# A change to a kernel

A Trainium2 kernel in raw Bass for eight cores. Each change is traced through the code before it is run; then its result is given, and at the end why.

## The inputs

From the reference program:

~~~python
kernel_name = 'mk_recurrent_d1_jaxref_1024_8ab2b6'
def setup_inputs(seed: int = 0):
    np.random.seed(seed)
    _w = jnp.asarray
    def _L0_attn_setup():
        import jax, jax.numpy as jnp
        import numpy as np
        D_MODEL = 1024
        NUM_HEADS = 16
        D_K = D_MODEL // NUM_HEADS
        ROPE_THETA = 10000.0
        def _apply_rope(t):
            S, dk = (t.shape[-2], t.shape[-1])
            inv_freq = 1.0 / ROPE_THETA ** (jnp.arange(0, dk, 2) / dk)
            angles = jnp.outer(jnp.arange(S), inv_freq)
            cos = jnp.repeat(jnp.cos(angles), 2, axis=-1).astype(t.dtype)
            sin = jnp.repeat(jnp.sin(angles), 2, axis=-1).astype(t.dtype)
            t_even = t[..., 0::2]
            t_odd = t[..., 1::2]
            t_rot = jnp.stack([-t_odd, t_even], axis=-1).reshape(t.shape)
            return t * cos + t_rot * sin
        key = jax.random.key(seed)
        kx, kq, kk, kv, ko = jax.random.split(key, 5)
        B, S = (4, 2048)
        std = (2.0 / (D_MODEL + D_MODEL)) ** 0.5
        def w(k):
            return jax.random.truncated_normal(k, -3.0, 3.0, (D_MODEL, D_MODEL), jnp.float32) * std
        return {'x': jax.random.normal(kx, (B, S, D_MODEL), jnp.float32), 'Wq': w(kq), 'Wk': w(kk), 'Wv': w(kv), 'Wo': w(ko)}
    _L0_attn_in = _L0_attn_setup()
    def _L0_ffn_setup():
        import jax, jax.numpy as jnp
        import numpy as np
        B, S, H, F, G = (8, 2048, 1024, 4096, 128)
        EPS = 1e-05
        def _dequant(q, scales, g):
            K, N = q.shape
            w = (q.astype(jnp.float32) - 128.0).reshape(K // g, g, N) * scales[:, None, :]
            return w.reshape(K, N)
        key = jax.random.key(seed)
        ks = jax.random.split(key, 8)
        x = jax.random.normal(ks[0], (B, S, H), dtype=jnp.float32)
        ln_gamma = jnp.ones((H,), jnp.float32)
        ln_beta = jnp.zeros((H,), jnp.float32)
        fc1_q = jax.random.randint(ks[1], (H, F), 0, 256, dtype=jnp.int32)
        fc2_q = jax.random.randint(ks[2], (F, H), 0, 256, dtype=jnp.int32)
        fc1_scales = jax.random.uniform(ks[3], (H // G, F), jnp.float32) * 0.02 + 0.001
        fc2_scales = jax.random.uniform(ks[4], (F // G, H), jnp.float32) * 0.02 + 0.001
        fc1_bias = jax.random.normal(ks[5], (F,), jnp.float32) * 0.02
        fc2_bias = jax.random.normal(ks[6], (H,), jnp.float32) * 0.02
        return {'x': x, 'ln_gamma': ln_gamma, 'ln_beta': ln_beta, 'fc1_q': fc1_q, 'fc1_scales': fc1_scales, 'fc1_bias': fc1_bias, 'fc2_q': fc2_q, 'fc2_scales': fc2_scales, 'fc2_bias': fc2_bias}
    _L0_ffn_in = _L0_ffn_setup()
    _d = {
        "L0_attn_x": _L0_attn_in["x"],
        "L0_attn_Wq": _L0_attn_in["Wq"],
        "L0_attn_Wk": _L0_attn_in["Wk"],
        "L0_attn_Wv": _L0_attn_in["Wv"],
        "L0_attn_Wo": _L0_attn_in["Wo"],
        "L0_ffn_ln_gamma": _L0_ffn_in["ln_gamma"],
        "L0_ffn_ln_beta": _L0_ffn_in["ln_beta"],
        "L0_ffn_fc1_q": _L0_ffn_in["fc1_q"],
        "L0_ffn_fc1_scales": _L0_ffn_in["fc1_scales"],
        "L0_ffn_fc1_bias": _L0_ffn_in["fc1_bias"],
        "L0_ffn_fc2_q": _L0_ffn_in["fc2_q"],
        "L0_ffn_fc2_scales": _L0_ffn_in["fc2_scales"],
        "L0_ffn_fc2_bias": _L0_ffn_in["fc2_bias"],
    }
    _x0 = _d["L0_attn_x"]
    _d["L0_attn_x"] = jax.random.normal(jax.random.fold_in(jax.random.key(seed), 1), (8, 2048, 1024), dtype=_x0.dtype)
    del _x0
    return _d
~~~

## The kernel

This version passes the check below. Parts that the changes do not touch are left out, as marked.

~~~python
import numpy as np
import ml_dtypes
from contextlib import ExitStack
import concourse.bass as bass
import concourse.mybir as mybir
from concourse.bass_utils import run_bass_kernel_spmd
F32 = mybir.dt.float32
BF16 = mybir.dt.bfloat16
I32 = mybir.dt.int32
AF = mybir.ActivationFunctionType
ALU = mybir.AluOpType
AX = mybir.AxisListType
S = 2048
D = 1024
H = 16
DK = 64
F = 4096
NT = S // 128
NCH = D // 128
NFC = F // 128
NP = H // 2
EPS = 1e-5
LN8 = float(np.log(0.125))
BASE = 16896
TOP = 229344
class Eng:
    def __init__(self, sem):
        self.sem = sem
        self.n = 0
        self.items = []
        self.seen = {}
    def do(self, fn):
        self.items.append(fn)
    def tick(self, fn):
        self.n += 1
        self.items.append(lambda e: fn(e).then_inc(self.sem, 1))
        return (self.sem, self.n)
    def wait(self, *toks):
        for tok in toks:
            if tok is None:
                continue
            sem, v = tok
            if self.seen.get(sem.num, 0) >= v:
                continue
            self.seen[sem.num] = v
            self.items.append(lambda e, sem=sem, v=v: e.wait_ge(sem, v))
    def dma(self, slot, out, in_):
        slot.n += 16
        self.items.append(lambda e: e.dma_start(out=out, in_=in_).then_inc(slot.sem, 16))
        return (slot.sem, slot.n)
class Slot:
    def __init__(self, sem):
        self.sem = sem
        self.n = 0
def fap(t, dims, offset=0):
    return bass.AP(t, offset, [[t.shape[1], 128]] + [list(d) for d in dims])
def build_nc():
    nc = bass.Bass("TRN2", target_bir_lowering=False)
    nc.sbuf_base = TOP
    x_d = nc.dram_tensor("x", [S, D], F32, kind="ExternalInput")
    wq_d = nc.dram_tensor("wq", [NP * 128, D], F32, kind="ExternalInput")
    wk_d = nc.dram_tensor("wk", [NP * 128, D], F32, kind="ExternalInput")
    wv_d = nc.dram_tensor("wv", [D, D], F32, kind="ExternalInput")
    wo_d = nc.dram_tensor("wo", [D, D], F32, kind="ExternalInput")
    gam_d = nc.dram_tensor("ln_gamma", [128, NCH], F32, kind="ExternalInput")
    bet_d = nc.dram_tensor("ln_beta", [128, NCH], F32, kind="ExternalInput")
    q1_d = nc.dram_tensor("fc1_q", [NFC * 128, D], I32, kind="ExternalInput")
    s1_d = nc.dram_tensor("fc1_scales", [NFC, D], F32, kind="ExternalInput")
    b1_d = nc.dram_tensor("fc1_bias", [128, NFC], F32, kind="ExternalInput")
    q2_d = nc.dram_tensor("fc2_q", [F, D], I32, kind="ExternalInput")
    s2_d = nc.dram_tensor("fc2_scales", [NFC, D], F32, kind="ExternalInput")
    b2_d = nc.dram_tensor("fc2_bias", [D], F32, kind="ExternalInput")
    ang_d = nc.dram_tensor("angles", [96, S], F32, kind="ExternalInput")
    idn_d = nc.dram_tensor("ident", [128, 128], F32, kind="ExternalInput")
    msk_d = nc.dram_tensor("cmask", [128, 128], F32, kind="ExternalInput")
    out_d = nc.dram_tensor("out", [S, D], F32, kind="ExternalOutput")
    y_d = nc.dram_tensor("y_spill", [8 * 128, NFC * 256], BF16, kind="Internal")
    w1_d = nc.dram_tensor("w1_deq", [NFC * 128, D], BF16, kind="Internal")
    w2_d = nc.dram_tensor("w2_deq", [F, D], BF16, kind="Internal")
    g2_d = nc.dram_tensor("g2_row", [16, 128], F32, kind="Internal")
    def at(name, cols, dt, off):
        return nc.alloc_sbuf_tensor_at(name, [128, cols], dt, offset=off).ap().tensor
    pos = [BASE]
    def const(name, cols, dt, size):
        off = pos[0]
        pos[0] += (cols * size + 31) // 32 * 32
        return at(name, cols, dt, off)
    gam = const("gam", NCH, F32, 4)
    bet = const("bet", NCH, F32, 4)
    b1 = const("b1", NFC, F32, 4)
    b2h = const("b2h", D, F32, 4)
    idn = const("idn", 128, BF16, 2)
# ... lines 93 to 96 left out
    ones_row = const("ones_row", 128, BF16, 2)
    mv = const("mv", 2 * NT, F32, 4)
    bst = const("bst", 24, F32, 4)
    r1 = const("r1", NT, F32, 4)
    lnv = const("lnv", NT, F32, 4)
    nb = const("nb", NT, F32, 4)
    g2t = const("g2t", NT, F32, 4)
    g2b = const("g2b", 128, F32, 4)
    eps = const("eps", 1, F32, 4)
# ... lines 106 to 113 left out
    def region(size):
        off = pos[0]
        pos[0] += size
        assert pos[0] <= TOP, pos[0]
        return off
    RA, RB, RC = region(32768), region(32768), region(32768)
    RD = region(16384)
    RE = region(20480)
    RF = region(12288)
    RG = region(18432)
    RH = region(8192)
    RI = region(8192)
    RK = region(20480)
    xn = at("xn", NCH * S, BF16, RA)
    v_tm = at("v_tm", NT * D, BF16, RB)
    o_fm = at("o_fm", NP * S, BF16, RC)
    qb = [[at(f"qk{i}{j}", S, BF16, RD + 8192 * i + 4096 * j) for j in range(2)] for i in range(2)]
# ... lines 131 to 154 left out
    wo = at("wo_sb", NCH * D, BF16, RG)
    ybuf = [at("ybuf0", NFC * 256, BF16, RK), at("ybuf1", NFC * 256, BF16, RA),
            at("ybuf2", NFC * 256, BF16, RA + 16384)]
    xt = [at(f"xt{i}", D, F32, RI + 4096 * i) for i in range(2)]
    tf = [at(f"tf{i}", D, F32, RH + 4096 * i) for i in range(2)]
    with ExitStack() as es:
        def sem(name):
            return es.enter_context(nc.semaphore(name))
        PE, VE, SC, GP, SP = (Eng(sem(n)) for n in ("cPE", "cVE", "cSC", "cGP", "cSP"))
        def slot(name):
            return Slot(sem(name))
        ps = [es.enter_context(nc.psum_tensor(f"ps{i}", [128, 1024], F32)) for i in range(4)]
        fb = [ps[3][:, 0:512], ps[3][:, 512:1024]]
        sl_c, sl_cp, sl_cm = slot("sC"), slot("sCP"), slot("sCM")
        sl_x = [slot(f"sX{i}") for i in range(8)]
# ... lines 170 to 188 left out
        def later(n, fn):
            put_off.append((now[0] + n, fn))
        def step():
            now[0] += 1
            heavy[0] = False
            due = [p for p in put_off if p[0] <= now[0]]
            for p in due:
                put_off.remove(p)
            for p in due:
                p[1]()
# ... lines 199 to 210 left out
        def load_wqk(m, wait=None):
            GP.wait(wait)
            GP.dma(sl_w[m % 2], wqk[m % 2][0][:], wq_d[128 * m:128 * (m + 1), :])
            return GP.dma(sl_w[m % 2], wqk[m % 2][1][:], wk_d[128 * m:128 * (m + 1), :])
# ... lines 215 to 217 left out
        def load_x(t):
            if t >= 5:
                SP.wait(t_xn[t - 5])
            t_x[t] = SP.dma(sl_x[t % 8], xbuf[t % 8][:], x_d[128 * t:128 * (t + 1), :])
# ... lines 222 to 234 left out
        def norm(t):
            xb, xo = xbuf[t % 8], xnb[t % 2]
            VE.wait(t_r1[t])
            tok = VE.tick(lambda e: e.tensor_scalar(
                nb[:, t:t + 1], mv[:, 2 * t:2 * t + 1], r1[:, t:t + 1], -1.0, ALU.mult, ALU.mult))
            SC.wait(tok, t_T.get(t - 2))
            t_xn[t] = SC.tick(lambda e: e.activation(
                xo[:], xb[:], AF.Identity, bias=nb[:, t:t + 1], scale=r1[:, t:t + 1]))
        def transp(t):
            xo = xnb[t % 2]
            pt = fb[t % 2].bitcast(BF16)
            PE.wait(t_xn[t], t_idn, t_ev.get(t - 2))
            for fc in range(NCH):
                fn = (lambda fc: lambda e: e.transpose(
                    pt[:, 128 * fc:128 * (fc + 1)], xo[:, 128 * fc:128 * (fc + 1)], idn[:]))(fc)
                if fc < NCH - 1:
                    PE.do(fn)
                else:
                    t_T[t] = PE.tick(fn)
        def to_xn(t):
            pt = fb[t % 2].bitcast(BF16)
            SC.wait(t_T[t])
            t_ev[t] = SC.tick(lambda e: e.activation(
                fap(xn, [[S, NCH], [1, 128]], offset=128 * t),
                pt.rearrange("p (a b) -> p a b", b=128), AF.Copy))
# ... lines 260 to 267 left out
        def take_bank():
            b = f_next[0] % 2
            f_next[0] += 1
            PE.wait(f_free[b])
            return b
        def side_bank():
            b = f_next[0] % 2
            PE.wait(f_free[b])
            return b
        def unit(m, j, tg, bank=None, free=None):
            state = {}
            def one(fc):
# ... lines 280 to 299 left out
                t_unit[(m, j, tg)] = tok
                VE.wait(tok, t_rope.get((m - 1, j)))
                t_raw[(m, j, tg)] = VE.tick(lambda e: e.tensor_copy(raw[j][:, 512 * tg:512 * (tg + 1)], p))
                if bank is None:
# ... lines 304 to 313 left out
        def load_wv(p):
            t_wv[p] = GP.dma(sl_wv[p], fap(wv[p], [[256, NCH], [1, 256]]),
                             bass.AP(wv_d, 256 * p, [[D, 128], [128 * D, NCH], [1, 256]]))
        def v_unit(p, t2, bank=None, free=None, put=None):
# ... lines 318 to 340 left out
                def out():
                    VE.wait(tok)
                    t_v[(p, t2)] = VE.tick(lambda e: e.tensor_copy(
                        fap(v_tm, [[D, 2], [1, 256]], offset=2 * D * t2 + 256 * p),
                        z.rearrange("p (a b) -> p a b", b=256)))
                    if bank is None:
                        f_free[state["b"]] = t_v[(p, t2)]
# ... lines 348 to 352 left out
        def swap(m, j):
            GP.wait(t_raw[(m, j, 3)], t_rope.get((m - 1, j)))
            for a, b in ((0, 32), (32, 0), (64, 96), (96, 64)):
                t_swap[(m, j)] = GP.dma(sl_sw[j], swp[j][a:a + 32, :], raw[j][b:b + 32, :])
        def square(m, j):
            VE.wait(t_raw[(m, j, 3)], t_sqf[0])
            t_sq[(m, j)] = VE.tick(lambda e: e.tensor_mul(sq[:], raw[j][:], raw[j][:]))
        def norm_mm(m, j):
            b = side_bank()
            src = sqb if (m, j) == (0, 1) else sq
            PE.wait(t_sq[(m, j)], t_gp0)
            for tg in range(4):
                fn = (lambda tg: lambda e: e.matmul(
                    ps[3][32 * tg:32 * (tg + 1), 512 * b:512 * (b + 1)], hsel[:],
                    src[:, 512 * tg:512 * (tg + 1)], start=True, stop=True,
                    tile_position=(0, 32 * tg), skip_group_check=True))(tg)
                if tg < 3:
                    PE.do(fn)
                else:
                    tok = PE.tick(fn)
            if src is sq:
                t_sqf[0] = tok
            VE.wait(tok)
            if j == 0:
                VE.wait(t_trn.get(m - 1))
            t_nm[(m, j)] = VE.tick(lambda e: e.reduce_max(nm[:, j:j + 1], fb[b], axis=AX.X))
            f_free[b] = t_nm[(m, j)]
        def bound_rows(m):
            b = side_bank()
            PE.wait(t_nm[(m, 0)], t_nm[(m, 1)], t_c)
            PE.do(lambda e: e.transpose(ps[3][0:1, 512 * b:512 * b + 128], nm[:, 0:1], idn_f[:]))
            tok = PE.tick(lambda e: e.transpose(ps[3][0:1, 512 * b + 128:512 * b + 256], nm[:, 1:2], idn_f[:]))
            t_trn[m] = tok
            VE.wait(tok)
            tok = VE.tick(lambda e: e.reduce_max(
                nm2[0:1, 0:2], ps[3][0:1, 512 * b:512 * b + 256].rearrange("p (a b) -> p a b", b=128), axis=AX.X))
            f_free[b] = tok
            VE.wait(tok)
            tok = VE.tick(lambda e: e.tensor_scalar(
                nm2[0:1, 2:3], nm2[0:1, 0:1], nm2[0:1, 1:2], 1e-18, ALU.mult, ALU.max))
            SC.wait(tok, t_gp0)
            tok = SC.tick(lambda e: e.activation(nm2[0:1, 3:4], nm2[0:1, 2:3], AF.Ln))
            SC.wait(tok)
            tok = SC.tick(lambda e: e.activation(nm2[0:1, 2:3], nm2[0:1, 3:4], AF.Exp, scale=0.5,
                                                 bias=ln8[0:1, 0:1]))
            VE.wait(tok)
            t_stb[m] = VE.tick(lambda e: e.tensor_scalar(
                stb[0:1, 0:1], nm2[0:1, 2:3], 1.0, -1.0, ALU.add, ALU.mult))
        def bound_bc(m):
            b = side_bank()
            PE.wait(t_stb[m])
            tok = PE.tick(lambda e: e.matmul(fb[b][:, 0:1], ones_row[0:1, :], stb[0:1, 0:1], start=True, stop=True))
            VE.wait(tok)
            t_neg[m] = VE.tick(lambda e: e.tensor_copy(negub[:, m:m + 1], fb[b][:, 0:1]))
            f_free[b] = t_neg[m]
        def rope(m, j):
            def by_sin():
                heavy[0] = True
                VE.wait(t_swap[(m, j)], t_cos)
                VE.do(lambda e: e.tensor_mul(swp[j][:], swp[j][:], sin_t[:]))
            def by_cos():
                heavy[0] = True
                tok = VE.tick(lambda e: e.tensor_mul(raw[j][:], raw[j][:], cos_t[:]))
                later(max(1, 1 + 20 * (m - 1) - now[0]), lambda: add(tok))
            def add(tok):
                heavy[0] = True
                VE.wait(tok, t_last_s.get(m - 2))
                t_rope[(m, j)] = VE.tick(lambda e: e.tensor_add(qb[m % 2][j][:], raw[j][:], swp[j][:]))
            by_sin()
            later(1, by_cos)
        t_s7, t_sq7, t_rope7, t_neg7, t_nm7, t_stb7 = {}, {}, {}, {}, {}, {}
        def quarter7(j, tg):
            lo, hi = 512 * tg, 512 * (tg + 1)
            GP.wait(t_raw[(NP - 1, j, tg)], t_rope[(NP - 2, j)])
            for a, b in ((0, 32), (32, 0), (64, 96), (96, 64)):
                t_s7[tg] = GP.dma(sl_s7[tg], swp[j][a:a + 32, lo:hi], raw[j][b:b + 32, lo:hi])
            VE.wait(t_sqf[0], t_raw[(NP - 1, j, tg)])
            t_sq7[(tg, j)] = VE.tick(lambda e: e.tensor_mul(
                sq[:, 512 * j:512 * (j + 1)], raw[j][:, lo:hi], raw[j][:, lo:hi]))
            if j == 1:
                later(3, lambda: products7(tg))
        def products7(tg):
            heavy[0] = True
            lo, hi = 512 * tg, 512 * (tg + 1)
            VE.wait(t_s7[tg], t_last_s[NP - 3])
            toks = []
            for j in range(2):
                VE.do((lambda j: lambda e: e.tensor_mul(swp[j][:, lo:hi], swp[j][:, lo:hi], sin_t[:, lo:hi]))(j))
                toks.append(VE.tick((lambda j: lambda e: e.tensor_mul(
                    raw[j][:, lo:hi], raw[j][:, lo:hi], cos_t[:, lo:hi]))(j)))
            for j in range(2):
                VE.wait(toks[j])
                t_rope7[tg] = VE.tick((lambda j: lambda e: e.tensor_add(
                    qb[(NP - 1) % 2][j][:, lo:hi], raw[j][:, lo:hi], swp[j][:, lo:hi]))(j))
            t_rope[(NP - 1, 1)] = t_rope7[tg]
        def norm7(tg):
            b = side_bank()
            PE.wait(t_sq7[(tg, 0)], t_sq7[(tg, 1)])
            for j in range(2):
                fn = (lambda j: lambda e: e.matmul(
                    ps[3][32 * j:32 * (j + 1), 512 * b:512 * (b + 1)], hsel[:], sq[:, 512 * j:512 * (j + 1)],
                    start=True, stop=True, tile_position=(0, 32 * j), skip_group_check=True))(j)
                if j == 0:
# ... lines 456 to 458 left out
            VE.wait(t_sqf[0])
            t_nm7[tg] = VE.tick(lambda e: e.reduce_max(nm7[0:64, tg:tg + 1], ps[3][0:64, 512 * b:512 * (b + 1)],
                                                       axis=AX.X))
            f_free[b] = t_nm7[tg]
        def rows7(tg):
            b = side_bank()
            PE.wait(t_nm7[tg])
            tok = PE.tick(lambda e: e.transpose(ps[3][0:1, 512 * b:512 * b + 64], nm7[0:64, tg:tg + 1],
                                                idn_f[0:64, 0:64]))
            VE.wait(tok)
            new = run7[0:1, 0:2] if tg == 0 else run7[0:1, 2:4]
            tok = VE.tick(lambda e: e.reduce_max(
                new, ps[3][0:1, 512 * b:512 * b + 64].rearrange("p (a b) -> p a b", b=32), axis=AX.X))
            f_free[b] = tok
            VE.wait(tok)
# ... lines 474 to 476 left out
            tok = VE.tick(lambda e: e.tensor_scalar(
                nm2[0:1, 2:3], run7[0:1, 0:1], run7[0:1, 1:2], 1e-18, ALU.mult, ALU.max))
            SC.wait(tok)
            tok = SC.tick(lambda e: e.activation(nm2[0:1, 3:4], nm2[0:1, 2:3], AF.Ln))
# ... lines 481 to 484 left out
            t_stb7[tg] = VE.tick(lambda e: e.tensor_scalar(
                stb[0:1, 0:1], nm2[0:1, 2:3], 1.0, -1.0, ALU.add, ALU.mult))
        def bc7(tg):
            b = side_bank()
            PE.wait(t_stb7[tg])
            tok = PE.tick(lambda e: e.matmul(fb[b][:, 0:1], ones_row[0:1, :], stb[0:1, 0:1], start=True, stop=True))
            VE.wait(tok)
            t_neg7[tg] = VE.tick(lambda e: e.tensor_copy(negub7[:, tg:tg + 1], fb[b][:, 0:1]))
            f_free[b] = t_neg7[tg]
# ... lines 494 to 503 left out
        def qk0(j, tg):
            p = ps[2][:, 512 * j:512 * (j + 1)]
            PE.wait(t_wqk[0], t_ev[4 * tg + 3], t_raw.get((0, j, tg - 1)))
            for fc in range(NCH):
                fn = (lambda fc: lambda e: e.matmul(
                    p, wqk[0][j][:, 128 * fc:128 * (fc + 1)], xn[:, S * fc + 512 * tg:S * fc + 512 * (tg + 1)],
                    start=(fc == 0), stop=(fc == NCH - 1)))(fc)
                if fc < NCH - 1:
                    PE.do(fn)
                else:
                    tok = PE.tick(fn)
            t_unit[(0, j, tg)] = tok
        def raw0(j, tg):
            VE.wait(t_unit[(0, j, tg)])
            t_raw[(0, j, tg)] = VE.tick(lambda e: e.tensor_copy(
                raw[j][:, 512 * tg:512 * (tg + 1)], ps[2][:, 512 * j:512 * (j + 1)]))
            GP.wait(t_raw[(0, j, tg)])
            for a, b in ((0, 32), (32, 0), (64, 96), (96, 64)):
                t_s0[tg] = GP.dma(sl_s0[tg], swp[j][a:a + 32, 512 * tg:512 * (tg + 1)],
                                  raw[j][b:b + 32, 512 * tg:512 * (tg + 1)])
        t_rope0 = {}
        def square0(tg):
            lo, hi = 512 * tg, 512 * (tg + 1)
            for j in range(2):
                dst = (sq, sqb)[j]
                VE.wait(t_raw[(0, j, tg)])
                t_sq[(0, j)] = VE.tick((lambda j, dst: lambda e: e.tensor_mul(
                    dst[:, lo:hi], raw[j][:, lo:hi], raw[j][:, lo:hi]))(j, dst))
        def rope0(tg):
            lo, hi = 512 * tg, 512 * (tg + 1)
            VE.wait(t_s0[tg], t_cos)
            toks = []
            for j in range(2):
                VE.do((lambda j: lambda e: e.tensor_mul(swp[j][:, lo:hi], swp[j][:, lo:hi], sin_t[:, lo:hi]))(j))
                toks.append(VE.tick((lambda j: lambda e: e.tensor_mul(
                    raw[j][:, lo:hi], raw[j][:, lo:hi], cos_t[:, lo:hi]))(j)))
            for j in range(2):
                VE.wait(toks[j])
                t_rope[(0, j)] = VE.tick((lambda j: lambda e: e.tensor_add(
                    qb[0][j][:, lo:hi], raw[j][:, lo:hi], swp[j][:, lo:hi]))(j))
            t_rope0[tg] = t_rope[(0, 1)]
        def v0(t2, put):
            for _, fn in v_unit(0, t2, bank=ps[t2 % 2][:, 0:512], free=t_v.get((0, t2 - 2)), put=put):
                fn()
        for t in range(NT + 2):
            if t < NT:
                stats(t)
            if 1 <= t <= NT:
                norm(t - 1)
                transp(t - 1)
            if 5 <= t + 4 < NT:
                load_x(t + 4)
            if t >= 2:
                to_xn(t - 2)
            if t == 12:
                GP.wait(t_x[12])
                load_wv(1)
                t_wqk[1] = load_wqk(1)
            if t == 10:
                for dst, src in load_c:
                    t_c = SP.dma(sl_c, dst[:], src)
            if t == 6:
                SC.wait(t_th)
                t_sin = SC.tick(lambda e: e.activation(wave[0:96, :], ang[0:96, :], AF.Sin))
                GP.wait(t_sin)
                for r in range(0, 128, 32):
                    k = 32 if r % 64 == 0 else 64
                    GP.dma(sl_tw, cos_t[r:r + 32, :], wave[0:32, :])
                    t_cos = GP.dma(sl_tw, sin_t[r:r + 32, :], wave[k:k + 32, :])
            tg, k = divmod(t - 5, 4)
            if 0 <= tg < 3:
                if k < 2:
                    qk0(k, tg)
                    later(2, (lambda k, tg: lambda: raw0(k, tg))(k, tg))
                else:
                    v0(2 * tg + k - 2, lambda out: later(2, out))
                if k == 3:
                    later(3, (lambda tg: lambda: square0(tg))(tg))
                    later(3 if tg > 0 else 5, (lambda tg: lambda: rope0(tg))(tg))
            step()
        while put_off:
            step()
        for j in range(2):
            qk0(j, 3)
        for k in range(2):
            v0(6 + k, lambda out: later(1, out))
        for j in range(2):
            raw0(j, 3)
        square0(3)
        step()
        for b in range(2):
            f_free[b] = t_ev[NT - 2 + b]
        now[0] = 0
        t_g2t = [None]
        def g2_chain():
            VE.wait(t_c, t_r1[NT - 1])
            tok = VE.tick(lambda e: e.tensor_mul(g2t[:], r1[:], r1[:]))
            VE.wait(tok)
            tok = VE.tick(lambda e: e.tensor_mul(g2t[:], g2t[:], fap(mv, [[2, NT]], offset=1)))
            SC.wait(tok)
            tok = SC.tick(lambda e: e.activation(lnv[:], g2t[:], AF.Ln, bias=eps[:, 0:1]))
            SC.wait(tok)
            tok = SC.tick(lambda e: e.activation(g2t[:], lnv[:], AF.Exp, scale=-0.5))
            t_g2t[0] = tok
            VE.do(lambda e: e.tensor_scalar_mul(b2h[:], b2h[:], 0.5))
        def g2_row():
            b = side_bank()
            PE.wait(t_g2t[0], t_c)
            tok = PE.tick(lambda e: e.transpose(ps[3][0:16, 512 * b:512 * b + 128], g2t[:, 0:16], idn_f[:]))
            VE.wait(tok)
            tok = VE.tick(lambda e: e.tensor_copy(g2b[0:16, :], ps[3][0:16, 512 * b:512 * b + 128]))
            f_free[b] = tok
            SP.wait(tok)
            t_row[0] = SP.dma(sl_g, g2_d[:], g2b[0:16, :])
        g2_chain()
        order = [("v", 1, range(0, 4)), ("q", 1, None), ("q", 2, None), ("v", 1, range(4, 6)),
                 ("q", 3, None), ("v", 1, range(6, 8)), ("q", 4, None), ("v", 2, range(0, 6)),
                 ("q", 5, None), ("v", 2, range(6, 8)), ("q", 6, None),
                 ("v", 3, range(0, 6)), ("t", 0, None), ("t", 1, None),
                 ("t", 2, None), ("v", 3, range(6, 8)), ("t", 3, None)]
        extra = [(0.0, (1.0, lambda: norm_mm(0, 0))), (4.0, (1.0, lambda: norm_mm(0, 1))),
                 (9.0, (0.2, lambda: bound_rows(0))), (20.0, (0.1, lambda: bound_bc(0))),
                 (44.0, (0.1, lambda: g2_row()))]
        units = []
        at_pos = 0.0
        for what, m, part in order:
            if what == "q":
                extra.append((at_pos + 42, (1.0, (lambda m: lambda: norm_mm(m, 0))(m))))
                extra.append((at_pos + 70, (1.0, (lambda m: lambda: norm_mm(m, 1))(m))))
                extra.append((at_pos + 76, (0.2, (lambda m: lambda: bound_rows(m))(m))))
                extra.append((at_pos + 91, (0.1, (lambda m: lambda: bound_bc(m))(m))))
                for j in range(2):
                    for tg in range(4):
                        units += unit(m, j, tg)
                at_pos += 64
            elif what == "t":
                extra.append((at_pos + 22, (0.5, (lambda m: lambda: norm7(m))(m))))
                extra.append((at_pos + 31, (0.1, (lambda m: lambda: rows7(m))(m))))
                extra.append((at_pos + 46, (0.1, (lambda m: lambda: bc7(m))(m))))
                for j in range(2):
                    units += unit(NP - 1, j, m)
                at_pos += 16
            else:
                for t2 in part:
                    units += v_unit(m, t2)
                at_pos += 8 * len(part)
        extra.sort(key=lambda x: x[0])
        fill = []
        at_pos = 0.0
        while units or extra:
            if extra and (extra[0][0] <= at_pos or not units):
                if extra[0][0] > at_pos:
                    fill.append((1.0, lambda: None))
                    at_pos += 1.0
                else:
                    fill.append(extra.pop(0)[1])
            else:
                fill.append(units.pop(0))
                at_pos += fill[-1][0]
        filled = [0.0]
        def fill_to(target):
            while fill and filled[0] + 0.5 * fill[0][0] <= target:
                cost, fn = fill.pop(0)
                filled[0] += cost
                fn()
        total = sum(c for c, _ in fill)
        lead = 40.0
        fill_to(lead)
        jobs = [(0, c) for c in range(NFC)] + [(1, c) for c in range(NFC)]
        n_att = 48
        t_dl, t_dv, t_ds = {}, {}, {}
        on_set = {}
        t_free0 = [t_xn[NT - 1], t_T[NT - 1], t_T[NT - 2], t_cos]
        def dq_set(k):
            return k % 3 if k < n_att else k % 2
        def dq_load(k):
            w, c = jobs[k]
            qd, sd = ((q1_d, s1_d), (q2_d, s2_d))[w]
            i = dq_set(k)
            if i in on_set:
                SP.wait(t_dv[on_set[i]])
            else:
                SP.wait(*t_free0)
            on_set[i] = k
            SP.dma(sl_dl[i], dqi[i][:], qd[128 * c:128 * (c + 1), :])
            t_dl[k] = SP.dma(sl_dl[i], dqs[i][:], bass.AP(sd, c * D, [[0, 128], [1, D]]))
        t_dso = {}
        def dq_do(k, dst=None):
            i = dq_set(k)
            out = dqo[i][:] if dst is None else dst
            VE.wait(t_dl[k], *t_free0)
            if dst is None:
                VE.wait(t_dso.get(i))
            t_dv[k] = VE.tick(lambda e: e.scalar_tensor_tensor(
                out, dqi[i][:], -128.0, dqs[i][:], ALU.add, ALU.mult))
        def dq_store(k):
            w, c = jobs[k]
            i = dq_set(k)
            SP.wait(t_dv[k])
            t_ds[k] = SP.dma(sl_ds[i], (w1_d, w2_d)[w][128 * c:128 * (c + 1), :], dqo[i][:])
            t_dso[i] = t_ds[k]
        def dq_next(k):
            dq_do(k)
            def after():
                dq_store(k)
                if k + 3 < n_att:
                    dq_load(k + 3)
            later(1, after)
        t_s, t_p, t_pfree = {}, {}, {}
        t_bank = [None, None]
        at_next = []
        t_o = {}
        slot_of = {}
        used = [0]
        t_exp_bank = {0: None, 1: None}
        def scores(m, qg, kt):
            half = kt % 2
            off = max(0, 128 * (kt - 4 * qg))
            n = 512 - off
            z = ps[half]
            qa, ka = qb[m % 2]
            if m == 0:
                PE.wait(t_rope0[qg])
            elif m == NP - 1:
                PE.wait(t_rope7[qg])
            else:
                PE.wait(t_rope[(m, 0)], t_rope[(m, 1)])
# ... lines 731 to 745 left out
        def probs(m, qg, kt, tok):
            half = kt % 2
            off = max(0, 128 * (kt - 4 * qg))
            n = 512 - off
            z = ps[half]
            u = used[0] % 6
            used[0] += 1
            slot_of[(m, qg, kt)] = u
            p = pbuf[u]
            bias = negub7[:, qg:qg + 1] if m == NP - 1 else negub[:, m:m + 1]
            SC.wait(tok, t_neg7[qg] if m == NP - 1 else t_neg[m], t_pfree.get(u))
            tok = SC.tick(lambda e: e.activation(
                fap(p, [[512, 2], [1, n]], offset=off), fap(z, [[512, 2], [1, n]], offset=off),
# ... lines 759 to 761 left out
        def mask(m, qg, kt):
            off = 128 * (kt - 4 * qg)
            p = pbuf[slot_of[(m, qg, kt)]]
            VE.wait(t_p[(m, qg, kt)], t_msk)
            t_p[(m, qg, kt)] = VE.tick(lambda e: e.tensor_mul(
                fap(p, [[512, 2], [1, 128]], offset=off), fap(p, [[512, 2], [1, 128]], offset=off),
                fap(msk, [[0, 2], [1, 128]])))
        def values(m, qg, c):
            K = 4 * qg + 4
            PE.wait(t_v[(m // 2, c)])
            for what in range(2):
                for kt in (2 * c, 2 * c + 1):
# ... lines 774 to 776 left out
                    if kt == 0:
                        PE.wait(t_bank[what])
                    for jj in range(2):
                        at_v = 1024 * kt + 64 * (2 * m + jj)
                        w = v_tm[:, at_v:at_v + 64] if what == 0 else ones64[:]
                        fn = (lambda what, jj, kt, p, off, w: lambda e: e.matmul(
                            ps[2][64 * jj:64 * (jj + 1), 512 * what + off:512 * (what + 1)], w,
                            p[:, 512 * jj + off:512 * (jj + 1)], start=(kt == 0), stop=(kt == K - 1),
                            tile_position=(0, 64 * jj), skip_group_check=True))(what, jj, kt, p, off, w)
# ... lines 786 to 793 left out
        def group_end(m, qg, tok):
            g = 4 * m + qg
            i = g % 2
            SC.wait(tok, t_o.get(g - 2))
            t_bank[1] = SC.tick(lambda e: e.activation(linv[i][:], ps[2][:, 512:1024], AF.Ln))
            SC.wait(t_bank[1])
            t_li = SC.tick(lambda e: e.activation(linv[i][:], linv[i][:], AF.Exp, scale=-1.0))
            def scale():
                VE.wait(t_li)
                VE.wait(t_xn[NT - 1])
                if m >= 4:
                    VE.wait(t_vmm[m - 4])
                t_o[g] = VE.tick(lambda e: e.tensor_mul(
                    o_fm[:, S * m + 512 * qg:S * m + 512 * (qg + 1)], ps[2][:, 0:512], linv[i][:]))
                t_bank[0] = t_o[g]
            at_next.append(scale)
        kinds = []
# ... lines 811 to 820 left out
        def load_g2():
            GP.wait(t_row[0])
            t_g2[0] = GP.dma(sl_gr, g2_rep[:], bass.AP(g2_d, 0, [[0, 128], [1, S]]))
        def make_h(fc):
            heavy[0] = True
            VE.wait(t_g2[0], t_c, t_unit[(NP - 1, 1, 3)])
            tok = VE.tick(lambda e: e.tensor_mul(xn[:, S * fc:S * (fc + 1)], xn[:, S * fc:S * (fc + 1)], g2_rep[:]))
            later(1, lambda: shift_h(fc, tok))
        def shift_h(fc, tok):
            VE.wait(tok)
            t_h[fc] = VE.tick(lambda e: e.tensor_scalar(
                xn[:, S * fc:S * (fc + 1)], xn[:, S * fc:S * (fc + 1)], gam[:, fc:fc + 1], bet[:, fc:fc + 1],
                ALU.mult, ALU.add))
        t_w1, t_c1 = {}, {}
        def load_w1(f):
            if f < 4:
                SP.wait(t_unit[(NP - 1, 1, 3)])
            else:
                SP.wait(t_c1[f - 4])
            if f < 3:
                SP.wait(t_ds[NFC - 1], t_ds[NFC - 2], t_ds[NFC - 3])
            t_w1[f] = SP.dma(sl_w1[f % 4], w1t[f % 4][:], w1_d[128 * f:128 * (f + 1), :])
        done = 0
# ... lines 844 to 870 left out
            if c == 0 and prev:
                values(*prev)
            exps[1]()
            if s < last_fill:
                run += w
                fill_to(lead + (total - lead) * run / weight)
            else:
                fill_to(1e9)
            if c > 0:
                values(*prev)
            prev = (m, qg, c)
            if s == 100:
                load_g2()
            if ns - 11 <= s < ns - 3:
                make_h(s - ns + 11)
            if s == ns - 4:
                for f in range(3):
                    load_w1(f)
        step()
        for kt in (2 * prev[2], 2 * prev[2] + 1):
            mask(prev[0], prev[1], kt)
        values(*prev)
        for fn in at_next:
            fn()
        while done < n_att:
            dq_next(done)
            step()
            done += 1
        t_att = (PE.sem, PE.n)
        while put_off:
            step()
        t_y, t_z = {}, {}
        t_s_free, t_z_free, t_o_out, t_fin, t_xt, t_sd = {}, {}, {}, {}, {}, {}
        def load_y(g):
            i = g % 3
            if g == 0:
                SP.wait(t_dv[len(jobs) - 1], t_ys[NFC - 4])
                t_y[g] = SP.dma(sl_y[i], ybuf[i][:, 0:256 * (NFC - 3)], y_d[0:128, 0:256 * (NFC - 3)])
                return
            if g < 3:
                SP.wait(t_c1[NFC - 1])
            else:
                SP.wait(t_z[2 * (g - 3) + 1])
            SP.wait(t_ys[NFC - 1], t_ys[NFC - 2], t_ys[NFC - 3])
            t_y[g] = SP.dma(sl_y[i], ybuf[i][:], y_d[128 * g:128 * (g + 1), :])
        t_silu, t_ys = {}, {}
        ring = [ps[i][:, 512 * j:512 * (j + 1)] for i in (0, 1) for j in (0, 1)]
        t_ring = {}
        n_ring = 0
        t_w2 = None
        t_wo = None
        for f in range(NFC):
            if f + 3 < NFC:
                load_w1(f + 3)
            if f == 0:
                GP.wait(t_o[31], t_ds[n_att - 1], t_ds[n_att - 2], t_ds[n_att - 3], t_h[NCH - 1])
                SP.wait(t_att, t_ds[n_att - 1], t_ds[n_att - 2], t_ds[n_att - 3])
                VE.wait(t_att)
                for k in range(n_att, n_att + 2):
                    dq_load(k)
            if 18 <= f < 26:
                GP.wait(t_c1[f - 2])
                t_wo = GP.dma(sl_wo, wo[:, 1024 * (f - 18):1024 * (f - 17)], wo_d[128 * (f - 18):128 * (f - 17), :])
            if f < 16:
                t_w2 = SP.dma(sl_w2, w2a[:, 1024 * f:1024 * (f + 1)], w2_d[128 * f:128 * (f + 1), :])
            if 2 <= f < 18:
                k = n_att + f - 2
                dq_do(k, w2b[:, 1024 * (f - 2):1024 * (f - 1)])
                if k + 2 < len(jobs):
                    dq_load(k + 2)
            PE.wait(t_w1[f])
            for tg in range(4):
                k = n_ring % 4
                n_ring += 1
                if k in t_ring:
                    PE.wait(t_ring[k])
                elif n_ring <= 4:
                    PE.wait(t_exp_bank[k // 2])
                for fc in range(NCH):
                    if f == 0 and tg == 0:
                        PE.wait(t_h[fc])
                    fn = (lambda k, fc, f, tg: lambda e: e.matmul(
                        ring[k], w1t[f % 4][:, 128 * fc:128 * (fc + 1)],
                        xn[:, S * fc + 512 * tg:S * fc + 512 * (tg + 1)],
                        start=(fc == 0), stop=(fc == NCH - 1)))(k, fc, f, tg)
                    if fc < NCH - 1:
                        PE.do(fn)
                    else:
                        tok = PE.tick(fn)
                SC.wait(tok, t_ys.get(f - 3), t_c)
                if f < 3:
                    SC.wait(t_att)
                t_ring[k] = SC.tick((lambda k, f, tg: lambda e: e.activation(
                    yst[f % 3][:, 512 * tg:512 * (tg + 1)], ring[k], AF.Silu, bias=b1[:, f:f + 1]))(k, f, tg))
            t_c1[f] = tok
            if f == NFC - 1:
                load_y(0)
            SP.wait(t_ring[k])
            t_ys[f] = SP.dma(sl_ys[f % 3], bass.AP(y_d, 256 * f, [[NFC * 256, 128], [128 * NFC * 256, 8], [1, 256]]),
                             fap(yst[f % 3], [[256, 8], [1, 256]]))
        def load_xt(t):
            SP.wait(t_fin.get(t - 2), t_h[NCH - 1], t_rope7[3])
            t_xt[t] = SP.dma(sl_xt[t % 2], xt[t % 2][:], x_d[128 * t:128 * (t + 1), :])
        def out_proj(t):
            z = ps[2 - 2 * (t % 2)]
            PE.wait(t_wo, t_o[31], t_s_free.get(t - 2), t_bank[0], t_bank[1], t_ring[2], t_ring[3], t_ring[0], t_ring[1])
            for hf in range(2):
                for fc in range(NCH):
                    fn = (lambda hf, fc: lambda e: e.matmul(
                        z[:, 512 * hf:512 * (hf + 1)], o_fm[:, S * fc + 128 * t:S * fc + 128 * (t + 1)],
                        wo[:, 1024 * fc + 512 * hf:1024 * fc + 512 * (hf + 1)],
                        start=(fc == 0), stop=(fc == NCH - 1)))(hf, fc)
                    if (hf, fc) == (1, NCH - 1):
                        t_sd[t] = PE.tick(fn)
                    else:
                        PE.do(fn)
        def fc2(t):
            g, i = t // 2, (t // 2) % 3
            z = ps[3 - 2 * (t % 2)]
            sp = ps[2 - 2 * (t % 2)]
            PE.wait(t_y[g], t_w2, t_dv[len(jobs) - 1], t_z_free.get(t - 2), f_free[0], f_free[1])
            u = t % 2
            xx, ff = xt[u], tf[u]
            VE.wait(t_xt[t], t_o_out.get(t - 2), t_c1[NFC - 1])
            tok = VE.tick(lambda e: e.tensor_scalar(ff[:], xx[:], mv[:, 2 * t:2 * t + 1], r1[:, t:t + 1],
                                                    ALU.subtract, ALU.mult))
            VE.wait(tok)
            t_tf = VE.tick(lambda e: e.tensor_add(ff[:], ff[:], b2h[:]))
            for hf in range(2):
                lo, hi = 512 * hf, 512 * (hf + 1)
                for f in range(NFC):
                    wt = w2a if f < 16 else w2b
                    if g == 0 and f >= NFC - 3:
                        yy = yst[f % 3][:, 128 * t:128 * (t + 1)]
                    else:
                        yy = ybuf[i][:, 256 * f + 128 * (t % 2):256 * f + 128 * (t % 2) + 128]
                    fn = (lambda f, wt, lo, hi, yy: lambda e: e.matmul(
                        z[:, lo:hi], yy,
                        wt[:, 1024 * (f % 16) + lo:1024 * (f % 16) + hi],
                        start=(f == 0), stop=(f == NFC - 1)))(f, wt, lo, hi, yy)
                    if f < NFC - 1:
                        PE.do(fn)
                    else:
                        tok = PE.tick(fn)
                if hf == 1:
                    t_z[t] = tok
                VE.wait(tok, t_tf)
                tok = VE.tick((lambda lo, hi: lambda e: e.scalar_tensor_tensor(
                    ff[:, lo:hi], z[:, lo:hi], 0.5, ff[:, lo:hi], ALU.mult, ALU.add))(lo, hi))
                t_z_free[t] = tok
                SC.wait(tok)
                t_g = SC.tick((lambda lo, hi: lambda e: e.activation(ff[:, lo:hi], ff[:, lo:hi], AF.Silu))(lo, hi))
                VE.wait(t_g, t_sd[t])
                tok = VE.tick((lambda lo, hi: lambda e: e.tensor_mul(ff[:, lo:hi], ff[:, lo:hi], sp[:, lo:hi]))(lo, hi))
                t_s_free[t] = tok
                VE.wait(tok)
                tok = VE.tick((lambda lo, hi: lambda e: e.tensor_add(ff[:, lo:hi], ff[:, lo:hi], xx[:, lo:hi]))(lo, hi))
                t_fin[t] = tok
                SP.wait(tok)
                t_o_out[t] = SP.dma(sl_o[u], out_d[128 * t:128 * (t + 1), lo:hi], ff[:, lo:hi])
        load_xt(0)
        load_xt(1)
        load_y(1)
        load_y(2)
        out_proj(0)
        out_proj(1)
        for t in range(NT):
            if t >= 2:
                out_proj(t)
            fc2(t)
            if t + 2 < NT:
                load_xt(t + 2)
            if t % 2 == 1 and t // 2 + 3 < 8:
                load_y(t // 2 + 3)
        SP.wait(t_o_out[NT - 2], t_o_out[NT - 1])
        with nc.Block("main_block") as blk:
            blk.sync(lambda e: [f(e) for f in SP.items])
            blk.scalar(lambda e: [f(e) for f in SC.items])
            blk.vector(lambda e: [f(e) for f in VE.items])
            blk.tensor(lambda e: [f(e) for f in PE.items])
            blk.gpsimd(lambda e: [f(e) for f in GP.items])
    return nc
_CONST_CACHE = {}
def _constants():
    if _CONST_CACHE:
        return _CONST_CACHE
    i = np.arange(32)
    inv_freq = 10000.0 ** (-(2.0 * i) / DK)
    ang = np.outer(inv_freq, np.arange(S, dtype=np.float64))
    def wrap(a):
        a = (a + np.pi) % (2 * np.pi) - np.pi
        return np.clip(a, -3.1415925, 3.1415925).astype(np.float32)
    s = wrap(ang)
    _CONST_CACHE.update(
        angles=np.concatenate([wrap(ang + np.pi / 2), -s, s], axis=0),
        ident=np.eye(128, dtype=np.float32),
        cmask=(np.arange(128)[:, None] <= np.arange(128)[None, :]).astype(np.float32),
        wperm=np.array([64 * h + 2 * k + par for h in range(H) for par in range(2) for k in range(32)]),
    )
    return _CONST_CACHE
def kernel(L0_attn_x, L0_attn_Wq, L0_attn_Wk, L0_attn_Wv, L0_attn_Wo,
           L0_ffn_ln_gamma, L0_ffn_ln_beta, L0_ffn_fc1_q, L0_ffn_fc1_scales,
           L0_ffn_fc1_bias, L0_ffn_fc2_q, L0_ffn_fc2_scales, L0_ffn_fc2_bias):
    c = _constants()
    x = np.ascontiguousarray(np.asarray(L0_attn_x, dtype=np.float32))
    def pairs(w):
        w = np.asarray(w, np.float32)[:, c["wperm"]].reshape(NCH, 128, NP, 128)
        return np.ascontiguousarray(w.transpose(2, 1, 0, 3).reshape(NP * 128, D))
    q1 = np.asarray(L0_ffn_fc1_q, np.int32).reshape(NCH, 128, NFC, 128)
    s1 = np.asarray(L0_ffn_fc1_scales, np.float32).reshape(NCH, NFC, 128)
    shared = {
        "wq": pairs(L0_attn_Wq),
        "wk": pairs(L0_attn_Wk),
        "wv": np.ascontiguousarray(np.asarray(L0_attn_Wv, np.float32)),
        "wo": np.ascontiguousarray(np.asarray(L0_attn_Wo, np.float32)),
        "ln_gamma": np.ascontiguousarray(np.asarray(L0_ffn_ln_gamma, np.float32).reshape(NCH, 128).T),
        "ln_beta": np.ascontiguousarray(np.asarray(L0_ffn_ln_beta, np.float32).reshape(NCH, 128).T),
        "fc1_q": np.ascontiguousarray(q1.transpose(2, 1, 0, 3).reshape(NFC * 128, D)),
        "fc1_scales": np.ascontiguousarray(s1.transpose(1, 0, 2).reshape(NFC, D)),
        "fc1_bias": np.ascontiguousarray(np.asarray(L0_ffn_fc1_bias, np.float32).reshape(NFC, 128).T),
        "fc2_q": np.ascontiguousarray(np.asarray(L0_ffn_fc2_q, np.int32)),
        "fc2_scales": np.ascontiguousarray(np.asarray(L0_ffn_fc2_scales, np.float32)),
        "fc2_bias": np.ascontiguousarray(np.asarray(L0_ffn_fc2_bias, np.float32)),
        "angles": c["angles"], "ident": c["ident"], "cmask": c["cmask"],
    }
    in_maps = [dict(shared, x=np.ascontiguousarray(x[b])) for b in range(8)]
    nc = build_nc()
    res = run_bass_kernel_spmd(nc, in_maps, core_ids=list(range(8)))
    return np.stack([res.results[b]["out"] for b in range(8)], axis=0)
~~~

## The check

Each version is built for the chip and then run in the instruction-level simulator with its race detector on. The run must end, and the outputs must be finite and agree with the reference within bounds. A version can fail by a data race, a semaphore race, a deadlock, NaN or inf, wrong values, a read of memory that it has not written, or a refusal by the build. The simulator fills memory that was never written with NaN and refuses most reads of bytes that still belong to an earlier tile.

## Change 1, to the kernel above

~~~diff
--- before.py
+++ after.py
@@ -621,8 +621,8 @@
                  ("q", 5, None), ("v", 2, range(6, 8)), ("q", 6, None),
                  ("v", 3, range(0, 6)), ("t", 0, None), ("t", 1, None),
                  ("t", 2, None), ("v", 3, range(6, 8)), ("t", 3, None)]
-        extra = [(0.0, (1.0, lambda: norm_mm(0, 0))), (4.0, (1.0, lambda: norm_mm(0, 1))),
-                 (9.0, (0.2, lambda: bound_rows(0))), (20.0, (0.1, lambda: bound_bc(0))),
+        extra = [(0.0, (1.0, lambda: norm_mm(0, 0))), (7.0, (1.0, lambda: norm_mm(0, 1))),
+                 (17.0, (0.2, lambda: bound_rows(0))), (30.0, (0.1, lambda: bound_bc(0))),
                  (44.0, (0.1, lambda: g2_row()))]
         units = []
         at_pos = 0.0
@@ -973,7 +973,9 @@
             t_xt[t] = SP.dma(sl_xt[t % 2], xt[t % 2][:], x_d[128 * t:128 * (t + 1), :])
         def out_proj(t):
             z = ps[2 - 2 * (t % 2)]
-            PE.wait(t_wo, t_o[31], t_s_free.get(t - 2), t_bank[0], t_bank[1], t_ring[2], t_ring[3], t_ring[0], t_ring[1])
+            PE.wait(t_wo, t_o[31], t_s_free.get(t - 2), t_bank[0], t_bank[1])
+            if t == 1:
+                PE.wait(t_ring[0], t_ring[1], t_ring[2], t_ring[3])
             for hf in range(2):
                 for fc in range(NCH):
                     fn = (lambda hf, fc: lambda e: e.matmul(
@@ -996,8 +998,8 @@
                                                     ALU.subtract, ALU.mult))
             VE.wait(tok)
             t_tf = VE.tick(lambda e: e.tensor_add(ff[:], ff[:], b2h[:]))
-            for hf in range(2):
-                lo, hi = 512 * hf, 512 * (hf + 1)
+            parts = [(0, 512), (512, 768), (768, 1024)] if t == NT - 1 else [(0, 512), (512, 1024)]
+            for lo, hi in parts:
                 for f in range(NFC):
                     wt = w2a if f < 16 else w2b
                     if g == 0 and f >= NFC - 3:
@@ -1012,7 +1014,7 @@
                         PE.do(fn)
                     else:
                         tok = PE.tick(fn)
-                if hf == 1:
+                if hi == 1024:
                     t_z[t] = tok
                 VE.wait(tok, t_tf)
                 tok = VE.tick((lambda lo, hi: lambda e: e.scalar_tensor_tensor(
~~~

### Trace

1. The hunks, in order.
 - Hunk 1: three positions in `extra` move. `norm_mm(0, 1)` goes 4.0 → 7.0, `bound_rows(0)` 9.0 → 17.0, `bound_bc(0)` 20.0 → 30.0. They touch the `fb` banks (the two halves of `ps[3]`), `nm`, `nm2`, `stb` and `negub[:, 0:1]`.
 - Hunk 2: `out_proj` waits on `t_ring[0..3]` only when `t == 1`. It touches `ps[0]`, `ps[1]`, `ps[2]` and, indirectly, `yst`.
 - Hunk 3: for `t == NT - 1` the second output half of `fc2` is split into columns 512:768 and 768:1024 of `ps[1]`.
 - Hunk 4: `t_z[t]` is recorded when `hi == 1024`.

2. Hunk 1, order of building. Is `t_neg[0]` set before `probs(0, ...)` reads it? `lead = 40.0` and `fill_to(lead)` run before the attention loop. Before position 30, `fill` holds 30 of unit cost plus 1.0 + 1.0 + 0.2, so `bound_bc(0)` starts near `filled[0]` = 32.2, and 32.2 + 0.05 <= 40. The token exists. The order norm(0,0), norm(0,1), rows, bc is kept, so the `t_nm`, `t_stb` lookups succeed. The next extras for m = 1 start at 32 + 42 = 74, so `nm`, `nm2` and `stb` are not reused early.

3. Hunk 1, banks. `norm_mm(0, 0)` at 0 takes bank 0 with `f_next[0]` = 0. The first v unit then takes bank 0 after `f_free[0]`. At 7 the unit in progress (0 to 8) holds bank 0 and `f_next[0]` is 1, so `side_bank` gives bank 1. At 17 the third unit (16 to 24) holds bank 0 and the side bank is 1, last used by the second unit. At 30 the fourth unit holds bank 1 and the side bank is 0. Each `side_bank` waits on `f_free[b]`, and the v unit sets `f_free[state["b"]] = t_v[(p, t2)]` in `out`. When `out` is called is partly left out, yet the old position 9 sat in the same relation to the unit before it. Position 17 is one past the second unit's end at 16, as 9 was one past 8.

4. Hunk 1, source data. `norm_mm(0, 1)` reads `sqb`, whose address is left out. `PE.wait(t_sq[(m, j)], t_gp0)` orders the write before the read. The read is still inside the lead, before attention is emitted, and the first exponentials wait on `t_neg[0]`, which follows from this read. Nothing printed opens a new overwrite. `t_sqf[0]` is set only by `sq` sources and is untouched.

5. Hunk 2, `out_proj(0)`. It writes `z = ps[2]`. The ring is `ps[0]` and `ps[1]` only, from `ring = [ps[i][:, ...] for i in (0, 1) ...]`. The last readers of `ps[2]` are `t_o[31]` on VectorE and the `Ln` of `t_bank[1]` on ScalarE; both are still waited on. The Silu reads of `ps[0]` and `ps[1]` may overlap with it, in other banks.

6. Hunk 2, `out_proj(1)` and what leans on it. It writes `ps[0]` (rings 0 and 1) after waits on all four ring tokens. The tail calls `out_proj(0)`, `out_proj(1)`, then `fc2(0)`, so `fc2(1)` writing `ps[1]` (rings 2 and 3) is emitted later on the same TensorE queue. Is the read of `yst[f % 3]` for f = 29..31 in `fc2(0)` now unordered? Its own wait list lacks the ring tokens, and `t_y[0]` does not cover the last Silu of f = 31. But the wait in `out_proj(1)` stands ahead of it in the TensorE stream, and `t_ring[3]` is the last Silu of f = 31. That closes it. For t >= 2, `seen` would have dropped the waits anyway.

7. Hunk 2, `wo` and `o_fm`. `t_wo` and `t_o[31]` remain in the list for t = 0. No operand of `out_proj(0)` comes from the last Silu.

8. Hunk 3, t = 0 to 14. `parts` is [(0, 512), (512, 1024)], the old loop. Each part fills one whole bank: 512 × 4 = 2048 bytes.

9. Hunk 3, t = 15. `u` = 1, `z = ps[1]`, `sp = ps[0]`. Part A, columns 0:512, is bank 0 of `ps[1]`. Part B, columns 512:768, is bytes 2048 to 3071. Part C, columns 768:1024, is bytes 3072 to 4095. B and C are both in the second 2 KiB bank, on all 128 partitions. Each matmul output is 256 columns and legal in size.

10. Accumulation of B and C. C's first matmul has `start=True`, which clears the written bits of the whole bank. B's group has ended by then, since TensorE matmuls complete in program order. Only bits are cleared, so B's data stay. C then sets and accumulates its own columns. Values are not spoiled by the bits.

11. Who accesses that bank at once? After B, the last matmul ticks `tok`, and VectorE does `VE.wait(tok, t_tf)` then `scalar_tensor_tensor(... z[:, lo:hi] ...)` with lo:hi = 512:768, a read of the second bank. TensorE's next items are C's 32 matmuls into 768:1024 of the same bank. Does a wait stand between them? The only `PE.wait` in `fc2` is at its head, before all parts; the part loop holds only `PE.do` and `PE.tick`. So C starts as soon as B ends, while VectorE starts its read of B on B's semaphore.

12. Size of the overlap. At about 256 / 2.4 ns plus a small fixed cost, C's 32 matmuls take over 3 µs, and the 256-column read on VectorE lies inside that. The bytes are disjoint, so it might seem harmless. The Trainium skill (PSUM page, bank collisions) says otherwise: a TensorE write and a VectorE read in the same bank and quadrant collide whatever the columns, with an error and wrong reads, and the guard must be by bank. In the old code VectorE's read of one half overlapped only matmuls into the other bank. The suspicion stands.

13. Rest of the t = 15 tail. The read of `sp[:, 512:768]` waits on `t_sd[t]`, and no TensorE write to `ps[0]` follows. `ff` and `xx` slices are disjoint per part. The slot `sl_o[1]` gets three increments of 16; the final `SP.wait(t_o_out[NT - 2], t_o_out[NT - 1])` asks for the full total, so no partial count satisfies it. No later user of `ff` exists.

14. Hunk 4. `hi == 1024` holds exactly once per t, on the last part, so `t_z[t]` is the last matmul's token as before. No deadlock arises.

15. Weighing. Hunks 1, 2 and 4 close. Hunk 3 leaves one fault: at t = 15, VectorE's read of `ps[1][:, 512:768]` and TensorE's writes to `ps[1][:, 768:1024]` share a bank with nothing ordering them. It arises on every schedule, since neither side waits for the other. The bytes differ, so finite right values are the alternative if the checker looks at addresses only. The forecast is a PSUM bank conflict reported as a race.

Verdict before the run: it fails with a data race (chance of passing: 24 in 100).

### Result

The version failed with a data race.

~~~text
PsumBankConflict: PSUM bank conflict (core 0): DVE READ(ps1) and the earlier PE WRITE(ps1) both use PSUM bank 3, partitions 0-31, and nothing orders them: the earlier instruction is PE instruction #6451 and engine DVE is only synchronized with PE instructions through #6430.
Prior Instruction I-10627 :  PE Matmult out=[dt.float32@ps1_set+768:[[1024, 128], [1, 256]]] in=[dt.bfloat16@w2b_123_set+4864:[[16384, 128], [1, 256]], dt.bfloat16@ybuf1_133_set+5248:[[8192, 128], [1, 128]]] start_tensor_calc=False stop_tensor_calc=False tile_size=(128, 128) tile_position=(0, 0) 
Current Instruction I-3378 : DVE TensorScalarPtr out=[dt.float32@tf1_138_set+512:[[1024, 128], [1, 256]]] in=[dt.float32@ps1_set+512:[[1024, 128], [1, 256]], 0.5, dt.float32@tf1_138_set+512:[[1024, 128], [1, 256]]] op0=AluOpType.mult reverse0=False op1=AluOpType.add reverse1=False apply_transpose=False is_tensor_scalar_addr=False is_scalar_tensor_tensor=True is_tensor_tensor_scan=False negate_second_output=False  update:S[cVE]++1
~~~

## Trying a fix

Step 11 found it: DVE `I-3378` reads `ps1` at 512, synchronized only through PE #6430, while PE #6451 writes `ps1` at 768, both in bank 3. The third part can take another bank: `ps[3]`, after `t_z_free[14]`, which keeps the split's overlap; a wait inside `ps[1]` would lose the overlap with VectorE's read of `ps[1]`.

~~~diff
--- before.py
+++ after.py
@@ -1001,4 +1001,8 @@
             parts = [(0, 512), (512, 768), (768, 1024)] if t == NT - 1 else [(0, 512), (512, 1024)]
             for lo, hi in parts:
+                zp = z[:, lo:hi]
+                if lo == 768:
+                    PE.wait(t_z_free[t - 1])
+                    zp = ps[3][:, lo:hi]
                 for f in range(NFC):
                     wt = w2a if f < 16 else w2b
@@ -1007,8 +1011,8 @@
                     else:
                         yy = ybuf[i][:, 256 * f + 128 * (t % 2):256 * f + 128 * (t % 2) + 128]
-                    fn = (lambda f, wt, lo, hi, yy: lambda e: e.matmul(
-                        z[:, lo:hi], yy,
+                    fn = (lambda f, wt, lo, hi, yy, zp: lambda e: e.matmul(
+                        zp, yy,
                         wt[:, 1024 * (f % 16) + lo:1024 * (f % 16) + hi],
-                        start=(f == 0), stop=(f == NFC - 1)))(f, wt, lo, hi, yy)
+                        start=(f == 0), stop=(f == NFC - 1)))(f, wt, lo, hi, yy, zp)
                     if f < NFC - 1:
                         PE.do(fn)
@@ -1018,6 +1022,6 @@
                     t_z[t] = tok
                 VE.wait(tok, t_tf)
-                tok = VE.tick((lambda lo, hi: lambda e: e.scalar_tensor_tensor(
-                    ff[:, lo:hi], z[:, lo:hi], 0.5, ff[:, lo:hi], ALU.mult, ALU.add))(lo, hi))
+                tok = VE.tick((lambda lo, hi, zp: lambda e: e.scalar_tensor_tensor(
+                    ff[:, lo:hi], zp, 0.5, ff[:, lo:hi], ALU.mult, ALU.add))(lo, hi, zp))
                 t_z_free[t] = tok
                 SC.wait(tok)
~~~

The 768:1024 part now lands in the last bank of `ps[3]`, whose final reader, the second half of t = 14, is waited for. VectorE reads `ps[1]` meanwhile, in a different bank. Binding `zp` as an argument keeps each deferred instruction on its own tensor. The wait cannot deadlock, since `t_z_free[14]` needs nothing from t = 15. The failing run had already reached the last tile, so little remains that a hidden fault could occupy. Chance of passing: 94 in 100.

The patched version passed the check.

The pass confirms that `ps[3][:, 768:1024]` behind `PE.wait(t_z_free[t - 1])` removes the bank conflict; the patched version was not run on a chip. The patch cures the fault and keeps all three parts and the overlap. It gives up only that the third part's matmuls must wait for tile 14's reads. The moved `extra` positions and the `t == 1` ring waits passed only together with it, so neither is proven alone.

## Why change 1 failed

The rule comes from the message and the PSUM skill page: two engines in one bank and quadrant need ordering even at disjoint columns. That page measured a collision error and mostly wrong reads, so an overlap would harm a chip run; this kernel on a chip is not run. The previous loop was protected because its two halves filled separate banks.

The trace in hindsight. The forecast was right. Steps 11 and 12 decided it: no TensorE wait between the pieces, and a guard needed by bank rather than by address. Step 15's doubt, "if the checker looks at addresses only", is settled by the message, which names one bank for disjoint columns. Step 3 rested on left-out `v_unit` lines and partly on the old position 9; step 4 rested on the unprinted address of `sqb`.

To carry over. When an output is split into smaller pieces so that evacuation overlaps the next matmuls, check that the piece being read and the piece being written do not share a PSUM bank within one 32-partition quadrant, or that a wait orders them; disjoint columns are not enough.
